# A change to a kernel

A Trainium2 kernel in Tile for eight cores. Each change is traced through the code before it is run; then its result is given, and at the end why.

## The inputs

From the reference program:

~~~python
kernel_name = 'mk_prb_d1_jaxref_r8_384e9b'
_drawn_inputs = setup_float32
def setup_float32(seed: int=0):
    np.random.seed(seed)
    _w = jnp.asarray
    def _L0_attn_setup():
        import math
        import jax, jax.numpy as jnp
        import numpy as np
        B, N, D = (4, 512, 128)
        H, M = (16, 64)
        HD = D // H
        EPS = 1e-06
        def favor_features(data, proj):
            hd = data.shape[-1]
            m = proj.shape[0]
            dn = data / math.sqrt(hd)
            norm_sq = 0.5 * jnp.sum(dn * dn, axis=-1, keepdims=True)
            comb = jnp.einsum('bhnd,md->bhnm', dn, proj) - norm_sq
            comb = comb - jnp.max(comb, axis=-1, keepdims=True)
            return jnp.exp(comb) / math.sqrt(m) + EPS
        key = jax.random.key(0)
        ks = jax.random.split(key, 6)
        x = jax.random.normal(ks[0], (B, N, D), dtype=jnp.float32)
        qkv_w = jax.random.normal(ks[1], (3 * D, D), dtype=jnp.float32) * (1.0 / math.sqrt(D))
        qkv_b = jnp.zeros((3 * D,), dtype=jnp.float32)
        proj_w = jax.random.normal(ks[2], (D, D), dtype=jnp.float32) * (1.0 / math.sqrt(D))
        proj_b = jnp.zeros((D,), dtype=jnp.float32)
        pm = jax.random.normal(ks[3], (M, HD), dtype=jnp.float32)
        pm = pm / jnp.linalg.norm(pm, axis=-1, keepdims=True)
        return {'x': x, 'qkv_w': qkv_w, 'qkv_b': qkv_b, 'proj_w': proj_w, 'proj_b': proj_b, 'projection_matrix': pm}
    _L0_attn_in = _L0_attn_setup()
    def _L0_ffn_setup():
        import jax, jax.numpy as jnp
        import numpy as np
        E = 8
        D = 128
        H = 256
        TOP_K = 2
        key = jax.random.key(0)
        k_x, k_g, k_w1, k_w2 = jax.random.split(key, 4)
        B, S = (4, 256)
        inp = {'input': jax.random.normal(k_x, (B, S, D), dtype=jnp.float32), 'Wg': jax.random.normal(k_g, (D, E), dtype=jnp.float32) * 0.02, 'W1': jax.random.normal(k_w1, (E, D, H), dtype=jnp.float32) * 0.02, 'b1': jnp.zeros((E, H), dtype=jnp.float32), 'W2': jax.random.normal(k_w2, (E, H, D), dtype=jnp.float32) * 0.02, 'b2': jnp.zeros((E, D), dtype=jnp.float32)}
        return inp
    _L0_ffn_in = _L0_ffn_setup()
    _d = {'L0_attn_x': _L0_attn_in['x'], 'L0_attn_qkv_w': _L0_attn_in['qkv_w'], 'L0_attn_qkv_b': _L0_attn_in['qkv_b'], 'L0_attn_proj_w': _L0_attn_in['proj_w'], 'L0_attn_proj_b': _L0_attn_in['proj_b'], 'L0_attn_projection_matrix': _L0_attn_in['projection_matrix'], 'L0_ffn_Wg': _L0_ffn_in['Wg'], 'L0_ffn_W1': _L0_ffn_in['W1'], 'L0_ffn_b1': _L0_ffn_in['b1'], 'L0_ffn_W2': _L0_ffn_in['W2'], 'L0_ffn_b2': _L0_ffn_in['b2']}
    _x0 = _d['L0_attn_x']
    _d['L0_attn_x'] = jax.random.normal(jax.random.fold_in(jax.random.key(0), 1), (8, 1024, 128), dtype=_x0.dtype)
    del _x0
    return _d
def setup_float32(seed=0):
    import zlib
    import numpy as np
    out = dict(_drawn_inputs(seed))
    spreads = {'L0_attn_qkv_b': (0.0, 0.1),
     'L0_attn_proj_b': (0.0, 0.1),
     'L0_ffn_b1': (0.0, 0.538),
     'L0_ffn_b2': (0.0, 0.1)}
    factors = {'L0_attn_projection_matrix': 8.0}
    for name, (base, spread) in spreads.items():
        noise = np.random.default_rng([zlib.crc32(name.encode()), seed]).standard_normal(out[name].shape)
        drawn = base * np.exp(spread * noise) if base else spread * noise
        out[name] = jnp.asarray(drawn.astype(out[name].dtype))
    for name, factor in factors.items():
        out[name] = (out[name] * factor).astype(out[name].dtype)
    return out
def setup_inputs():
    return {k: jnp.asarray(v).astype(jnp.bfloat16) for k, v in setup_float32(0).items()}
~~~

## The kernel

This version passes the check below.

~~~python
import math
import ml_dtypes
import numpy as np
from concourse import bass, mybir
from concourse.libnrt import PhysicalAddress, get_dma_mask_from_physical, logical_to_physical_core_id
BF = mybir.dt.bfloat16
F32 = mybir.dt.float32
ALU = mybir.AluOpType
ACT = mybir.ActivationFunctionType
AX = mybir.AxisListType
PSUM = bass.MemoryType.PSUM
T = 8
EPS = 1e-6
LN_EPS = 1e-5
GROUPS = ((0, 4), (4, 2), (6, 2))
UNSCALED = ((0, 6), (0, 7))
ON_DVE = ((1, 6), (1, 7), (2, 6), (2, 7))
SPLIT_LAST = False
BANKS = 7
ORDER = """
w1a v0 ks3 vc0 lg km3.0 ks0 ks1 R1 ka3.0 w1b kx3.0 km0.1 v1 e8 pk1 km1.1 vc1 ka0.1 pkc1 k8a ka1.1 vsum km3.1 up0.6.1
kx0.1 R2 ka3.1 re0.6.1 ks7 kx3.1 km1.0 sTt kx1.1 sTc ka1.0 km7.1 ks6 b2 kx1.0 vs km0.0 ka7.1 vsc kx7.1 ks5 km6.0 ka0.0
up0.7.0 km5.0 kx0.0 ka6.0 re0.7.0 km6.1 kv0 kv1 kx6.0 ka5.0 km7.0 ks4 kx5.0 ka6.1 km4.1 ka7.0 kx6.1 ks2 km4.0 ka4.1
kx7.0 qp0 kx4.1 km2.0 ka4.0 up0.6.0 qpc0 km2.1 qp1 ka2.0 re0.6.0 km5.1 ka2.1 xs0.1 kx2.0 qs1 ka5.1 kx2.1 qm1.1 kx5.1
xs0.3 qs3 qm1.0 up0.1.0 qpc1 kv2 kv3 qm3.0 re0.1.0 qs0 xs0.5 up0.3.1 qm3.1 kx4.0 qs4 re0.3.1 kv4 qm4.0 kv5 xs0.2 up0.5.1
qm0.1 up0.5.0 re0.5.1 up0.1.1 kv6 qm0.0 re0.5.0 mu0.6.1 kv7 up0.2.1 re0.1.1 qm4.1 up0.2.0 qs2 re0.2.1 qt0 kvq xs0.4 qs7
qm2.1 re0.2.0 po0 dn0.1.1 qm2.0 up0.7.1 xs1.4 up2.6.1 up0.4.1 re0.7.1 c8 dn0.5.1 qc0 qm7.1 qt1 re0.4.1 cs up0.4.0
mu0.7.1 dn0.1.0 csc qc1 re0.4.0 qs5 qm7.0 dn0.6.1 dn0.3.1 qm5.1 qd0.0 mu0.6.0 qm5.0 dn0.2.0 eq0.0.2 dn0.2.1 re2.6.1
mu0.7.0 qt2 dn0.6.0 eq0.0.1 qc2 dn0.4.1 eq0.0.0 qd0.1 xs0.0 eq0.0.3 up1.4.0 up1.6.0 eq0.1.1 dn0.7.0 re1.6.0 up1.6.1
dn0.7.1 eq0.1.0 re1.6.1 xs1.2 up1.7.0 up0.0.0 eq0.1.2 re1.7.0 dn0.5.0 qs6 re0.0.0 up2.7.1 xs1.3 up0.3.0 qm6.1 re1.4.0
dn0.4.0 re0.3.0 up1.2.1 wp re2.7.1 dn0.0.0 re1.2.1 up1.7.1 qm6.0 xs1.0 dn0.3.0 wpc eq0.1.3 up2.3.0 up2.2.1 re1.7.1
up0.0.1 re2.3.0 qt3 nd1 re0.0.1 cst qc3 xs1.1 up1.0.0 re2.2.1 ns1 dn0.0.1 re1.0.0 qd1.0 y0a xs1.5 nd0 rd1 eq1.0.2
up1.1.1 at1 po1 eq1.0.0 dn1.7.1 dn1.6.0 ns0 dn1.7.0 aT1 re1.1.1 up1.5.1 up1.5.0 rd0 eq1.0.1 up2.5.0 dn1.1.1 ac1 dn1.0.0
at0 dn1.2.1 re1.5.0 dn1.6.1 dn1.4.0 re2.5.0 qd1.1 re1.5.1 eq1.0.3 aT0 dn1.5.0 eq1.1.2 up2.7.0 ac0 dn1.5.1 up1.2.0
re2.7.0 pj0 eq1.1.0 up2.6.0 po2 y0 dn2.2.1 eq1.1.1 dn2.6.1 up1.0.1 dn2.5.0 eq1.1.3 dn2.7.0 re2.6.0 up2.0.1 up1.3.0
dn2.7.1 re1.0.1 dn2.6.0 nd2 re2.0.1 re1.3.0 nd3 re1.2.0 ns2 dn1.3.0 up1.3.1 ns3 up1.1.0 up1.4.1 re1.3.1 up2.2.0 rd2
dn1.2.0 re1.4.1 up2.0.0 rd3 up2.4.1 re2.2.0 up2.5.1 at2 dn1.4.1 re2.4.1 dn1.3.1 at3 up2.1.1 re2.5.1 aT2 up2.4.0 re1.1.0
dn1.0.1 ac2 aT3 re2.4.0 dn2.5.1 dn1.1.0 ac3 re2.0.0 pj1 dn2.4.0 re2.1.1 pj2 y1 dn2.0.0 up2.3.1 dn2.1.1 up2.1.0 re2.3.1
dn2.4.1 dn2.0.1 re2.1.0 dn2.2.0 dn2.3.1 dn2.3.0 dn2.1.0 y2
"""
SC = 1.0 / math.sqrt(8.0)
CHUNKS = ((0, 4), (4, 2), (6, 2))
def input_shard_spec():
    return {"L0_attn_x": (("core_a", "core_b", "hbm"), None, None)}
def _constants():
    p = np.arange(128)
    pmask = np.zeros((128, 16))
    pmask[p, p // 8] = 1.0
    tmask = np.zeros((128, 8))
    tmask[np.arange(64), np.arange(64) // 8] = 1.0
    ind = np.zeros((128, 512))
    for h in range(16):
        ind[8 * h, (h % 8) * 64 : (h % 8) * 64 + 64] = -1.0
    cols = {
        "ident": np.eye(128),
        "pmask": pmask,
        "tmask": tmask,
        "tie": np.tile((np.arange(8) * -1e-6)[None, :], (128, 8)),
        "neg": -np.eye(128),
        "ind": ind,
    }
    at, n = {}, 0
    for k, v in cols.items():
        at[k] = (n, n + v.shape[1])
        n += v.shape[1]
    return at, np.concatenate(list(cols.values()), 1).astype(ml_dtypes.bfloat16)
def kernel(tc, ins, outs):
    nc = tc.nc
    out = outs[0]
    x_in = ins["L0_attn_x"]
    at, cval = _constants()
    cdram = nc.inline_tensor(cval, name="consts_bf16")
    sdram = nc.dram_tensor("scores_bounce", [64, 128], BF)
    W1, Wg = ins["L0_ffn_W1"], ins["L0_ffn_Wg"]
    with (
        tc.tile_pool(name="const", bufs=1) as cp,
        tc.tile_pool(name="work", bufs=1) as wp,
        tc.tile_pool(name="fpool", bufs=3) as fp,
        tc.tile_pool(name="small", bufs=4) as sp,
        tc.tile_pool(name="ps_sc", bufs=BANKS, space=PSUM) as psc,
        tc.tile_pool(name="ps_kv", bufs=1, space=PSUM) as pskv,
    ):
        nc.scalar.preload_act_table_set("natural_log_exp_and_others")
        pm = cp.tile([64, 8], BF, name="pm")
        nc.scalar.dma_start(out=pm[:], in_=ins["L0_attn_projection_matrix"][:, :])
        bq = cp.tile([128, 3], BF, name="bq")
        nc.scalar.dma_start(out=bq[:], in_=ins["L0_attn_qkv_b"][:].rearrange("(c o) -> o c", o=128))
        x = wp.tile([128, T, 128], BF, name="x")
        xv = x_in[0, :, :].rearrange("(p t) d -> p t d", t=T)
        for h in range(2):
            nc.sync.dma_start(out=x[:, 4 * h : 4 * h + 4, :], in_=xv[:, 4 * h : 4 * h + 4, :])
        first = at["neg"][0]
        C = cp.tile([128, first], BF, name="C")
        nc.sync.dma_start(out=C[:], in_=cdram[:, 0:first])
        wq = cp.tile([128, 3, 128], BF, name="wq")
        nc.sync.dma_start(out=wq[:], in_=ins["L0_attn_qkv_w"][:, :].rearrange("(c o) d -> o c d", o=128))
        wgraw = cp.tile([128, 2, 8], BF, name="wgraw")
        D = cp.tile([128, cval.shape[1] - first], BF, name="D")
        cc_ = lambda k: C[:, at[k][0] : at[k][1]] if at[k][0] < first else D[:, at[k][0] - first : at[k][1] - first]
        w1raw, w1last = [], []
        for i in range(2):
            es = slice(4 * i, 4 * i + 4)
            wr = cp.tile([128, 4, 256], BF, name=f"w1raw{i}")
            nc.sync.dma_start(out=wr[:], in_=W1[es, :, :].rearrange("e d h -> d e h"))
            wl = cp.tile([128, 4, 256], BF, name=f"w1last{i}")
            nc.sync.dma_start(out=wl[:], in_=W1[es, 127:128, :].rearrange("e d h -> d e h").broadcast_to([128, 4, 256]))
            if i == 0:
                nc.sync.dma_start(out=wgraw[:, 0, :], in_=Wg[:, :])
                nc.sync.dma_start(out=wgraw[:, 1, :], in_=Wg[127:128, :].broadcast_to([128, 8]))
                nc.sync.dma_start(out=D[:], in_=cdram[:, first:])
            w1raw.append(wr)
            w1last.append(wl)
        wp_raw = cp.tile([128, 128], BF, name="wp_raw")
        nc.sync.dma_start(out=wp_raw[:], in_=ins["L0_attn_proj_w"][:, :])
        w2 = cp.tile([128, 16, 128], BF, name="w2")
        nc.sync.dma_start(out=w2[:], in_=ins["L0_ffn_W2"][:, :, :].rearrange("e (c h) d -> h (e c) d", h=128))
        b2rep = cp.tile([64, 128], BF, name="b2rep")
        nc.sync.dma_start(out=b2rep[:], in_=ins["L0_ffn_b2"][:, :].unsqueeze(0).broadcast_to([T, 8, 128]))
        b2blk = cp.tile([65, T, 128], BF, name="b2blk")
        nc.sync.dma_start(
            out=b2blk[64:65, :, :], in_=ins["L0_attn_proj_b"][:].unsqueeze(0).unsqueeze(0).broadcast_to([1, T, 128])
        )
        ident = cc_("ident")
        def bank(name):
            return psc.tile([128, 512], F32, name=name, tag="sc")
        def long_bank(name):
            if BANKS == 8:
                return bank(name)
            return pskv.tile([128, 512], F32, name=name, tag="kv")
        ET = mybir.EngineType
        order = tc.manual_schedule(engines={ET.Pool, ET.PE, ET.DVE, ET.Activation})
        order.__enter__()
        eps_t = cp.tile([128, 1], F32, name="eps_t")
        nc.vector.memset(eps_t[:], LN_EPS)
        ones = cp.tile([128, 128], BF, name="ones")
        nc.vector.memset(ones[:], 1.0)
        xn = wp.tile([128, T, 128], BF, name="xn")
        nc.gpsimd.memset(xn[:, :, 127:128], 1.0)
        qm = cp.tile([128, T, 16, 8], BF, name="qm")
        nc.vector.memset(qm[:], 0.0)
        km = cp.tile([128, T, 16, 8], BF, name="km")
        nc.vector.memset(km[:], 0.0)
        kvq = cp.tile([128, 8, 18], BF, name="kvq")
        nc.vector.memset(kvq[:], 0.0)
        sT = cp.tile([65, 128], BF, name="sT")
        nc.vector.memset(sT[64:65, :], 1.0)
        vaug = cp.tile([128, T, 16, 9], BF, name="vaug")
        nc.gpsimd.memset(vaug[:, :, :, 8:9], 1.0)
        st = wp.tile([128, T, 6], F32, name="st")
        mv = wp.tile([128, T, 2], F32, name="mv")
        rstd = wp.tile([128, T], F32, name="rstd")
        nmr = wp.tile([128, T], F32, name="nmr")
        xT = wp.tile([128, T, 128], BF, name="xT")
        wT = cp.tile([128, 4, 128], BF, name="wT")
        pmt = cp.tile([128, 64], BF, name="pmt")
        pm2 = cp.tile([128, 16, 64], BF, name="pm2")
        warm = bank("warm")
        def warm_up(n):
            for _ in range(n):
                nc.tensor.matmul(warm[:, 0:128], lhsT=ones[:], rhs=ones[:], start=True, stop=True)
        def stats(t):
            nc.vector.bn_stats(out=st[:, t, :], in_=x[:, t, :])
        def aggr(t):
            nc.vector.bn_aggr(out=mv[:, t, :], in_=st[:, t, :])
        def inv(h):
            sl = slice(h * 4, h * 4 + 4)
            nc.scalar.activation(out=rstd[:, sl], in_=mv[:, sl, 1], func=ACT.Ln, bias=eps_t[:])
            nc.scalar.activation(out=rstd[:, sl], in_=rstd[:, sl], func=ACT.Exp, scale=-0.5)
        def shift(h):
            sl = slice(h * 4, h * 4 + 4)
            nc.vector.scalar_tensor_tensor(
                out=nmr[:, sl], in0=mv[:, sl, 0], scalar=-1.0, in1=rstd[:, sl], op0=ALU.mult, op1=ALU.mult
            )
        def norm_act(t):
            nc.scalar.activation(
                out=xn[:, t, 0:127], in_=x[:, t, 0:127], func=ACT.Identity, scale=rstd[:, t : t + 1], bias=nmr[:, t : t + 1]
            )
        def norm(t):
            nc.vector.tensor_scalar(
                out=xn[:, t, 0:127], in0=x[:, t, 0:127], scalar1=mv[:, t, 0:1], scalar2=rstd[:, t : t + 1],
                op0=ALU.subtract, op1=ALU.mult,
            )
        def half_transpose(h):
            xT_ps = bank("xT_ps")[:].bitcast(BF)[:, 0:512].rearrange("p (t n) -> p t n", n=128)
            for t in range(h * 4, h * 4 + 4):
                nc.tensor.transpose(xT_ps[:, t % 4, :], xn[:, t, :], ident)
            return xT_ps
        warm_up(16)
        pmr = cp.tile([64, 16, 8], BF, name="pmr")
        nc.gpsimd.tensor_copy(pmr[:], pm[:].unsqueeze(1).broadcast_to([64, 16, 8]))
        pm_ps = bank("pm_ps")[:, 0:64]
        nc.tensor.matmul(pm_ps, lhsT=pmr[:].rearrange("m r d -> m (r d)"), rhs=ident[0:64, 0:64], start=True, stop=True)
        wqs = cp.tile([128, 3, 128], BF, name="wqs")
        nc.gpsimd.tensor_tensor(
            out=wqs[:, :, 0:127], in0=wq[:, :, 0:127], in1=wq[:, :, 127:128].broadcast_to([128, 3, 127]), op=ALU.subtract
        )
        nc.gpsimd.tensor_copy(wqs[:, :, 127], bq[:])
        wT_ps = bank("wT_ps")[:].bitcast(BF).rearrange("p (c o) -> p c o", o=128)
        for c in range(3):
            nc.tensor.transpose(wT_ps[:, c, :], wqs[:, c, :], ident)
        warm_up(6)
        def pm_blocks(f):
            sl = slice(8 * f, 8 * f + 8)
            nc.gpsimd.tensor_tensor(
                out=pm2[:, sl, :],
                in0=pmt[:].unsqueeze(1).broadcast_to([128, 8, 64]),
                in1=cc_("pmask")[:, sl].unsqueeze(2).broadcast_to([128, 8, 64]),
                op=ALU.mult,
            )
        stats(0)
        for t in range(1, 5):
            stats(t)
            aggr(t - 1)
        inv(0)
        nc.scalar.copy(pmt[:], pm_ps)
        pm_blocks(0)
        pm_blocks(1)
        for t in range(5, 8):
            stats(t)
            aggr(t - 1)
        shift(0)
        norm_act(1)
        norm(0)
        aggr(7)
        inv(1)
        norm(2)
        norm(3)
        nc.scalar.copy(wT[:, 0:3, :], wT_ps[:, 0:3, :])
        tp0 = half_transpose(0)
        shift(1)
        norm_act(6)
        norm(4)
        nc.vector.tensor_copy(xT[:, 0:4, :], tp0)
        norm(5)
        norm(7)
        wg = cp.tile([128, 2, 8], BF, name="wg")
        wg32 = cp.tile([128, 8], F32, name="wg32")
        nc.gpsimd.tensor_tensor(out=wg32[:], in0=wgraw[:, 0, :], in1=wgraw[:, 1, :], op=ALU.subtract)
        nc.gpsimd.tensor_copy(wg[:, 0, :], wg32[:])
        nc.gpsimd.tensor_tensor(out=wg[:, 1, :], in0=wg32[:], in1=wg[:, 0, :], op=ALU.subtract)
        pm2f = pm2[:].rearrange("p j m -> p (j m)")
        xTf = xT[:].rearrange("d t n -> d (t n)")
        kT = wp.tile([128, 1024], BF, name="kT")
        qT = wp.tile([128, 1024], BF, name="qT")
        w1 = [cp.tile([128, 4, 256], BF, name=f"w1{i}") for i in range(2)]
        for i in (1, 0):
            nc.sync.dma_start(out=w1[i][127:128, :, :], in_=ins["L0_ffn_b1"][4 * i : 4 * i + 4, :].unsqueeze(0))
        F = wp.tile([128, T, 8, 128], BF, name="F")
        kmT = wp.tile([128, T, 128], BF, name="kmT")
        lg = wp.tile([128, T, 8], F32, name="lg")
        top = wp.tile([128, T, 8], F32, name="top")
        d8 = wp.tile([128, T, 8], F32, name="d8")
        e8 = wp.tile([128, T, 8], F32, name="e8")
        k8 = wp.tile([128, T, 8], F32, name="k8")
        z8 = wp.tile([128, T], F32, name="z8")
        s8 = wp.tile([128, T, 8], BF, name="s8")
        sB = wp.tile([128, T, 8, 128], BF, name="sB")
        vt = wp.tile([128, 4, 144], F32, name="vt")
        vsum = wp.tile([128, 144], BF, name="vsum")
        vs = wp.tile([128, 144], F32, name="vs")
        c8 = wp.tile([128, 144], BF, name="c8")
        cst = wp.tile([128, 144], F32, name="cst")
        qmT = wp.tile([128, T, 128], BF, name="qmT")
        qmTf = qmT[:].rearrange("p t n -> p (t n)")
        Eq = wp.tile([128, 8, 1024], BF, name="Eq")
        hT = wp.tile([128, 16, 1024], BF, name="hT")
        attnT = wp.tile([128, T, 128], BF, name="attnT")
        y = wp.tile([128, T, 128], BF, name="y")
        y0a = wp.tile([128, 4, 128], F32, name="y0a")
        xs = {}
        ind = cc_("ind")
        va = vaug[:].rearrange("p t h u -> p t (h u)")
        B = {}
        S = {}
        def pk(h):
            B["pk", h] = bank("p_ps")
            mm(B["pk", h][:], wT[:, 1, :], xTf[:, 512 * h : 512 * h + 512])
        def pkc(h):
            nc.scalar.copy(kT[:, 512 * h : 512 * h + 512], B["pk", h][:])
        def lg_():
            S["lg"] = bank("lg_ps")[:, 0:64].rearrange("p (t e) -> p t e", e=8)
            for t in range(T):
                nc.tensor.matmul(S["lg"][:, t, :], lhsT=xT[:, t, :], rhs=wg[:, 0, :], start=True, stop=False)
                nc.tensor.matmul(S["lg"][:, t, :], lhsT=xT[:, t, :], rhs=wg[:, 1, :], start=False, stop=True)
        def mm(out_, lhsT, rhs, start=True, stop=True, **kw):
            nc.tensor.matmul(out_, lhsT=lhsT, rhs=rhs, start=start, stop=stop, skip_group_check=True, **kw)
        pk(0)
        pkc(0)
        tp1 = half_transpose(1)
        nc.vector.tensor_copy(xT[:, 4:8, :], tp1)
        def R1():
            nc.vector.tensor_tensor(out=lg[:], in0=S["lg"], in1=cc_("tie").rearrange("p (t e) -> p t e", e=8), op=ALU.add)
            for t in range(T):
                nc.vector.max(out=top[:, t, :], in_=lg[:, t, :])
            nc.vector.tensor_tensor(out=d8[:], in0=lg[:], in1=top[:, :, 0:1].broadcast_to([128, T, 8]), op=ALU.subtract)
        def e8_():
            nc.scalar.activation(out=e8[:], in_=d8[:], func=ACT.Exp)
        def k8a():
            nc.vector.tensor_tensor(out=k8[:], in0=lg[:], in1=top[:, :, 1:2].broadcast_to([128, T, 8]), op=ALU.is_ge)
        def R2():
            nc.vector.tensor_tensor(out=k8[:], in0=k8[:], in1=e8[:], op=ALU.mult)
            nc.vector.tensor_reduce(out=z8[:], in_=k8[:], op=ALU.add, axis=AX.X)
            nc.vector.reciprocal(out=z8[:], in_=z8[:])
            nc.vector.tensor_tensor(out=s8[:], in0=k8[:], in1=z8[:].unsqueeze(2).broadcast_to([128, T, 8]), op=ALU.mult)
        def sTt():
            S["sT"] = bank("sT_ps")[:].bitcast(BF)[0:64, 0:128]
            nc.tensor.transpose(S["sT"], s8[:].rearrange("p t e -> p (t e)"), ident)
        def sTc():
            nc.vector.tensor_copy(sT[0:64, :], S["sT"])
            nc.sync.dma_start(out=sdram[:, :], in_=sT[0:64, :])
            sv = sdram[:, :].rearrange("(t e) n -> t e n", e=8)
            for h, w in ((0, 2), (1, 4)):
                for i in range(0, 8, w):
                    s4, es = slice(4 * h, 4 * h + 4), slice(i, i + w)
                    nc.sync.dma_start(out=sB[:, s4, es, :], in_=sv[s4, es, :].unsqueeze(0).broadcast_to([128, 4, w, 128]))
        def w1_(i):
            nc.gpsimd.tensor_tensor(out=w1[i][0:127], in0=w1raw[i][0:127], in1=w1last[i][0:127], op=ALU.subtract)
        def vsum_():
            nc.gpsimd.tensor_tensor(out=vt[:], in0=va[:, 0:4, :], in1=va[:, 4:8, :], op=ALU.add)
            nc.gpsimd.tensor_tensor(out=vt[:, 0:2, :], in0=vt[:, 0:2, :], in1=vt[:, 2:4, :], op=ALU.add)
            nc.gpsimd.tensor_tensor(out=vsum[:], in0=vt[:, 0, :], in1=vt[:, 1, :], op=ALU.add)
        def b2():
            nc.gpsimd.tensor_tensor(
                out=b2blk[0:64, :, :],
                in0=b2rep[:].unsqueeze(1).broadcast_to([64, T, 128]),
                in1=cc_("tmask")[0:64, :].unsqueeze(2).broadcast_to([64, T, 128]),
                op=ALU.mult,
            )
        def xs_(h, e):
            xs[h, e] = wp.tile([128, 4, 128], BF, name=f"xs{h}{e}")
            s4 = slice(4 * h, 4 * h + 4)
            nc.gpsimd.tensor_tensor(out=xs[h, e][:], in0=xT[:, s4, :], in1=sB[:, s4, e, :], op=ALU.mult)
        def v(h):
            B["v", h] = bank("v_ps")
            for t in range(4):
                mm(B["v", h][:, t * 128 : t * 128 + 128], xT[:, 4 * h + t, :], wT[:, 2, :])
        def vc(h):
            nc.scalar.copy(
                vaug[:, 4 * h : 4 * h + 4, :, 0:8].rearrange("p t h u -> p (t h) u"),
                B["v", h][:].rearrange("p (x u) -> p x u", u=8),
            )
        def qp(h):
            B["qp", h] = bank("q_ps")
            mm(B["qp", h][:], wT[:, 0, :], xTf[:, 512 * h : 512 * h + 512])
        def qpc(h):
            nc.scalar.copy(qT[:, 512 * h : 512 * h + 512], B["qp", h][:])
        def wp_():
            S["wp"] = bank("wp_ps")[:].bitcast(BF)[:, 0:128]
            nc.tensor.transpose(S["wp"], wp_raw[:], ident)
        def wpc():
            nc.scalar.copy(wT[:, 3, :], S["wp"])
        def heads(b):
            return b[:].rearrange("p (h m) -> p h m", m=64)
        def scores(name, src, t):
            for f in range(2):
                B[name, t, f] = bank("ps_" + name)
            for f in range(2):
                r = slice(64 * f, 64 * f + 64)
                mm(B[name, t, f][:], src[r, t * 128 : t * 128 + 128], pm2f[r, 512 * f : 512 * f + 512], tile_position=(64 * f, 0),
                   stop=(name == "q"))
        def ks(t):
            scores("k", kT, t)
        def km_(t, f):
            nc.vector.tensor_reduce(out=km[:, t, 8 * f : 8 * f + 8, 0], in_=heads(B["k", t, f]), op=ALU.max, axis=AX.X)
        def ka(t, f):
            mm(B["k", t, f][:], cc_("neg"), km[:, t, 8 * f : 8 * f + 8, 0].unsqueeze(2).broadcast_to([128, 8, 64]), start=False)
        def kt(t):
            S["kt", t] = bank("km_ps")[:].bitcast(BF)[:, 0:128]
            nc.tensor.transpose(S["kt", t], km[:, t, :, :].rearrange("p h d -> p (h d)"), ident)
        def kc(t):
            nc.vector.tensor_copy(kmT[:, t, :], S["kt", t])
        def kd(t):
            for f in range(2):
                r = slice(64 * f, 64 * f + 64)
                mm(B["k", t, f][:], kmT[r, t, :], ind[r, :], start=False, tile_position=(64 * f, 0))
        def kx(t, f):
            dst = F[:, t, 4 * f : 4 * f + 4, :].rearrange("p c u -> p (c u)")
            nc.scalar.activation(out=dst, in_=B["k", t, f][:], func=ACT.Exp, scale=SC)
        def kv(t):
            if t == 0:
                B["kv"] = long_bank("kv_ps")
            for c in range(8):
                mm(B["kv"][:, 18 * c : 18 * c + 18], F[:, t, c, :], vaug[:, t, 2 * c : 2 * c + 2, :].rearrange("p h u -> p (h u)"),
                   start=(t == 0 and c == 0), stop=(t == T - 1))
        def vs_():
            B["vs"] = bank("vs_ps")
            mm(B["vs"][:, 0:144], ones[:], vsum[:])
        def vsc():
            nc.scalar.activation(out=vs[:], in_=B["vs"][:, 0:144], func=ACT.Copy, scale=8.0 * EPS)
        def kvq_():
            for hh in range(2):
                r = slice(64 * hh, 64 * hh + 64)
                v3 = lambda a: a.rearrange("p (c u) -> p c u", u=18)[r, :, 9 * hh : 9 * hh + 9]
                nc.vector.tensor_tensor(out=kvq[r, :, 9 * hh : 9 * hh + 9], in0=v3(B["kv"][:, 0:144]), in1=v3(vs[:]), op=ALU.add)
        def c8_():
            nc.vector.tensor_scalar(
                out=c8[:], in0=kvq[:].rearrange("p c u -> p (c u)"), scalar1=8.0 * EPS, scalar2=None, op0=ALU.mult
            )
        def cs():
            B["cs"] = bank("cs_ps")
            mm(B["cs"][:, 0:144], ones[:], c8[:])
        def csc():
            nc.scalar.copy(cst[:], B["cs"][:, 0:144])
        def cst_():
            d = cst[:].rearrange("p (h u) -> p h u", u=9)[:, :, 8]
            nc.gpsimd.tensor_scalar(out=d, in0=d, scalar1=64.0 * EPS, scalar2=None, op0=ALU.add)
        def qs(t):
            scores("q", qT, t)
        def qm_(t, f):
            nc.vector.tensor_reduce(out=qm[:, t, 8 * f : 8 * f + 8, 0], in_=heads(B["q", t, f]), op=ALU.max, axis=AX.X)
        def qt(j):
            S["qt", j] = bank("qm_ps")[:].bitcast(BF)[:, 0:256].rearrange("p (i n) -> p i n", i=2)
            for i in range(2):
                nc.tensor.transpose(S["qt", j][:, i, :], qm[:, 2 * j + i, :, :].rearrange("p h d -> p (h d)"), ident)
        def qc(j):
            nc.vector.tensor_copy(qmT[:, 2 * j : 2 * j + 2, :], S["qt", j])
        def qd(g, a):
            gs = slice(512 * g, 512 * g + 512)
            for q in range(4):
                B["e", g, a, q] = bank("ps_e")
            for q in range(4):
                r = slice(32 * q, 32 * q + 32)
                c = 2 * q + a
                mm(B["e", g, a, q][:], pm2f[r, 128 * c : 128 * c + 128], qT[r, gs], stop=False, tile_position=(32 * q, 0))
            for q in range(4):
                r = slice(32 * q, 32 * q + 32)
                mm(B["e", g, a, q][:], ind[r, 256 * (q % 2) + 128 * a : 256 * (q % 2) + 128 * a + 128], qmTf[r, gs], start=False, tile_position=(32 * q, 0))
        def eq(g, a, q):
            nc.scalar.activation(
                out=Eq[:, 2 * q + a, 512 * g : 512 * g + 512], in_=B["e", g, a, q][:], func=ACT.Exp, scale=SC
            )
        def nd(p):
            w = B["nd", p] = bank("nd")
            for i in range(2):
                ts_ = slice(128 * (2 * p + i), 128 * (2 * p + i) + 128)
                for c in range(8):
                    mm(w[:, 144 * i + 18 * c : 144 * i + 18 * c + 18], Eq[:, c, ts_], kvq[:, c, :], start=(i == 0 and c == 0))
        def ns(p):
            S["ns", p] = sp.tile([128, 2, 16, 9], F32, name="ns")
            nc.vector.tensor_tensor(
                out=S["ns", p][:].rearrange("p i h u -> p i (h u)"), in0=B["nd", p][:, 0:288].rearrange("p (i k) -> p i k", i=2),
                in1=cst[:].unsqueeze(1).broadcast_to([128, 2, 144]), op=ALU.add,
            )
        def rd(p):
            S["rd", p] = sp.tile([128, 2, 16], F32, name="rd")
            nc.vector.reciprocal(out=S["rd", p][:], in_=S["ns", p][:, :, :, 8])
        def at_(p):
            S["at", p] = sp.tile([128, 2, 16, 8], BF, name="at_")
            nc.vector.tensor_tensor(
                out=S["at", p][:], in0=S["ns", p][:, :, :, 0:8], in1=S["rd", p][:].unsqueeze(3).broadcast_to([128, 2, 16, 8]),
                op=ALU.mult,
            )
        def aT(p):
            S["aT", p] = bank("aT")[:].bitcast(BF)[:, 0:256].rearrange("p (i n) -> p i n", i=2)
            for i in range(2):
                nc.tensor.transpose(S["aT", p][:, i, :], S["at", p][:, i, :, :].rearrange("p h u -> p (h u)"), ident)
        def ac(p):
            nc.vector.tensor_copy(attnT[:, 2 * p : 2 * p + 2, :], S["aT", p])
        def cols(g):
            t0, n = GROUPS[g]
            return slice(128 * t0, 128 * t0 + 128 * n)
        def up(g, e, c2):
            t0, n = GROUPS[g]
            h = t0 // 4
            rhs = xTf[:, cols(g)]
            if (h, e) in xs and (g, e) not in UNSCALED and (g, e) not in ON_DVE:
                rhs = xs[h, e][:, t0 - 4 * h : t0 - 4 * h + n, :].rearrange("d t n -> d (t n)")
            B["up", g, e, c2] = bank("hp")
            mm(B["up", g, e, c2][:, 0 : 128 * n], w1[e // 4][:, e % 4, c2 * 128 : c2 * 128 + 128], rhs)
        def re_(g, e, c2):
            t0, n = GROUPS[g]
            src = B["up", g, e, c2][:, 0 : 128 * n]
            dst = hT[:, 2 * e + c2, cols(g)]
            if (g, e) in ON_DVE:
                nc.vector.scalar_tensor_tensor(
                    out=dst.rearrange("h (t n) -> h t n", n=128), in0=src.rearrange("h (t n) -> h t n", n=128), scalar=0.0,
                    in1=sB[:, t0 : t0 + n, e, :], op0=ALU.max, op1=ALU.mult,
                )
            else:
                nc.scalar.activation(out=dst, in_=src, func=ACT.Relu)
        def mu(g, e, c2):
            t0, n = GROUPS[g]
            dst = hT[:, 2 * e + c2, cols(g)].rearrange("h (t n) -> h t n", n=128)
            nc.gpsimd.tensor_tensor(out=dst, in0=dst, in1=sB[:, t0 : t0 + n, e, :], op=ALU.mult)
        acc = {}
        def po(g):
            t0, n = GROUPS[g]
            for i in range(n):
                first = i == 0 or (SPLIT_LAST and g == 1 and i == 2)
                if first:
                    b = long_bank("po") if i == 0 and g < 2 else bank("po")
                    k = 0
                acc[t0 + i] = b[:, 128 * k : 128 * k + 128]
                B["po", t0 + i] = (b, k)
                k += 1
                mm(acc[t0 + i], sT[:], b2blk[:, t0 + i, :], start=first, stop=False)
        def dn(g, e, c2):
            t0, n = GROUPS[g]
            for t in range(t0, t0 + n):
                mm(acc[t], hT[:, 2 * e + c2, 128 * t : 128 * t + 128], w2[:, 2 * e + c2, :], start=False, stop=False)
        def tiles(t0, n):
            b, k = B["po", t0]
            return b[:, 128 * k : 128 * (k + n)].rearrange("p (t d) -> p t d", d=128)
        def y0a_():
            nc.vector.tensor_tensor(out=y0a[:], in0=tiles(0, 4), in1=x[:, 0:4, :], op=ALU.add)
        def pj(g):
            t0, n = GROUPS[g]
            if g == 0:
                B["pj"] = bank("pj")
            for i in range(n):
                dst = B["pj"][:, 128 * i : 128 * i + 128] if g == 0 else acc[t0 + i]
                mm(dst, attnT[:, t0 + i, :], wT[:, 3, :], start=(g == 0 and i == 0))
        def y_(g):
            if g == 0:
                nc.vector.tensor_tensor(
                    out=y[:, 0:4, :], in0=B["pj"][:].rearrange("p (t d) -> p t d", d=128), in1=y0a[:], op=ALU.add
                )
            else:
                t0 = GROUPS[g][0]
                nc.vector.tensor_tensor(out=y[:, t0 : t0 + 2, :], in0=tiles(t0, 2), in1=x[:, t0 : t0 + 2, :], op=ALU.add)
        def rs(g):
            mm(tiles(6, 2).rearrange("p t d -> p (t d)"), ident, x[:, 6:8, :].rearrange("p t d -> p (t d)"), start=False)
        def y1b():
            nc.scalar.copy(y[:, 6:8, :], tiles(6, 2))
        fixed = {
            "lg": lg_, "R1": R1, "e8": e8_, "k8a": k8a, "R2": R2, "sTt": sTt, "sTc": sTc, "vsum": vsum_, "b2": b2, "wp": wp_, "wpc": wpc,
            "vs": vs_, "vsc": vsc, "kvq": kvq_, "c8": c8_, "cs": cs, "csc": csc, "cst": cst_, "y0a": y0a_, "y1b": y1b,
            "w1a": lambda: w1_(0), "w1b": lambda: w1_(1),
        }
        indexed = {
            "v": v, "vc": vc, "qp": qp, "qpc": qpc, "pk": pk, "pkc": pkc, "ks": ks, "km": km_, "ka": ka, "kt": kt, "kc": kc, "kd": kd, "kx": kx, "kv": kv, "qs": qs,
            "qm": qm_, "qt": qt, "qc": qc, "qd": qd, "eq": eq, "nd": nd, "ns": ns, "rd": rd, "at": at_, "aT": aT, "ac": ac,
            "xs": xs_, "up": up, "re": re_, "mu": mu, "po": po, "dn": dn, "pj": pj, "y": y_, "rs": rs,
        }
        for name in ORDER.split():
            if name in fixed:
                fixed[name]()
            else:
                key = name.rstrip("0123456789.")
                indexed[key](*[int(i) for i in name[len(key) :].split(".")])
        order.__exit__(None, None, None)
        every = wp.tile([128, 8, T * 128], BF, name="every")
        ov = out[:, :, :].rearrange("r (p t) d -> p r (t d)", t=T)
        with tc.collective(replica_groups=[list(range(8))], shared_outs=[every[:]], sems=len(CHUNKS)) as cc:
            for arm in tc.SwitchCoreId([mybir.EngineType.Pool, mybir.EngineType.SP]):
                rank = arm.logical % 8
                base = arm.logical - rank
                n4 = arm.node_id_4
                me = arm.pa.phys
                dst = logical_to_physical_core_id(base, n4, trn_type="TRN2")
                pa = PhysicalAddress.from_phys(dst)
                if not rank:
                    cc.wait_entry_barrier(synchronizes=[every[:]])
                for k, (t0, n) in enumerate(CHUNKS):
                    fs = slice(t0 * 128, (t0 + n) * 128)
                    if rank:
                        cc.remote_dma(
                            every[:, rank, fs], y[:].rearrange("p t d -> p (t d)")[:, fs], remote_sem=cc.sems[k],
                            pid=pa.pnc, routing_id=pa.rid, dma_engine_mask=get_dma_mask_from_physical(me, dst),
                        )
                    else:
                        total = 0
                        for r in range(1, 8):
                            ph = logical_to_physical_core_id(base + r, n4, trn_type="TRN2")
                            total += bin(get_dma_mask_from_physical(ph, dst)).count("1")
                        cc.wait_inc(cc.sems[k], total, acquire=[every[:, :, fs]])
                        nc.sync.dma_start(out=ov[:, 0, fs], in_=y[:].rearrange("p t d -> p (t d)")[:, fs])
                        nc.sync.dma_start(out=ov[:, 1:8, fs], in_=every[:, 1:8, fs])
~~~

## The check

Each version is built for the chip and then run in the instruction-level simulator with its race detector on. The run must end, and the outputs must be finite and agree with the reference within bounds. A version can fail by a data race, a semaphore race, a deadlock, NaN or inf, wrong values, a read of memory that it has not written, or a refusal by the build. The simulator fills memory that was never written with NaN and refuses most reads of bytes that still belong to an earlier tile. Tile gives a tile its slot at its first write; tiles of one tag take their slots in the order in which the code first writes them, while other ready work may be reordered; a deadlock over slots is found when the kernel is built. The race detector takes semaphore waits and drains, with what follows from them, as order. Queue order serves between TensorE's matmuls and transposes, except in the row-tile case below; on another engine it does not order a compute instruction's write after an earlier compute instruction's read, whatever the distance. It also counts as data races, when nothing orders them, two engines on one PSUM bank and 32-partition quadrant, reads included; two matmuls from different row tiles of one tiling mode into one bank and quadrant; and two Pool instructions in which different Q7 cores both read or both write the same 16 partitions, the cores being counted from each operand's start partition. A wait on an engine's compute instruction covers its earlier compute instructions. Most reads of SBUF or PSUM bytes last written under another tensor's name are refused, padding included.

## Change 1, to the kernel above

~~~diff
--- before.py
+++ after.py
@@ -81,20 +81,22 @@
         tc.tile_pool(name="ps_kv", bufs=1, space=PSUM) as pskv,
     ):
         nc.scalar.preload_act_table_set("natural_log_exp_and_others")
-        pm = cp.tile([64, 8], BF, name="pm")
-        nc.scalar.dma_start(out=pm[:], in_=ins["L0_attn_projection_matrix"][:, :])
-        bq = cp.tile([128, 3], BF, name="bq")
-        nc.scalar.dma_start(out=bq[:], in_=ins["L0_attn_qkv_b"][:].rearrange("(c o) -> o c", o=128))
         x = wp.tile([128, T, 128], BF, name="x")
         xv = x_in[0, :, :].rearrange("(p t) d -> p t d", t=T)
         for h in range(2):
             nc.sync.dma_start(out=x[:, 4 * h : 4 * h + 4, :], in_=xv[:, 4 * h : 4 * h + 4, :])
+        wq = cp.tile([128, 3, 128], BF, name="wq")
+        nc.sync.dma_start(out=wq[:], in_=ins["L0_attn_qkv_w"][:, :].rearrange("(c o) d -> o c d", o=128))
         first = at["neg"][0]
         C = cp.tile([128, first], BF, name="C")
         nc.sync.dma_start(out=C[:], in_=cdram[:, 0:first])
-        wq = cp.tile([128, 3, 128], BF, name="wq")
-        nc.sync.dma_start(out=wq[:], in_=ins["L0_attn_qkv_w"][:, :].rearrange("(c o) d -> o c d", o=128))
+        pm = cp.tile([64, 8], BF, name="pm")
+        nc.sync.dma_start(out=pm[:], in_=ins["L0_attn_projection_matrix"][:, :])
+        bq = cp.tile([128, 3], BF, name="bq")
+        nc.sync.dma_start(out=bq[:], in_=ins["L0_attn_qkv_b"][:].rearrange("(c o) -> o c", o=128))
         wgraw = cp.tile([128, 2, 8], BF, name="wgraw")
+        nc.sync.dma_start(out=wgraw[:, 0, :], in_=Wg[:, :])
+        nc.sync.dma_start(out=wgraw[:, 1, :], in_=Wg[127:128, :].broadcast_to([128, 8]))
         D = cp.tile([128, cval.shape[1] - first], BF, name="D")
         cc_ = lambda k: C[:, at[k][0] : at[k][1]] if at[k][0] < first else D[:, at[k][0] - first : at[k][1] - first]
         w1raw, w1last = [], []
@@ -105,8 +107,6 @@
             wl = cp.tile([128, 4, 256], BF, name=f"w1last{i}")
             nc.sync.dma_start(out=wl[:], in_=W1[es, 127:128, :].rearrange("e d h -> d e h").broadcast_to([128, 4, 256]))
             if i == 0:
-                nc.sync.dma_start(out=wgraw[:, 0, :], in_=Wg[:, :])
-                nc.sync.dma_start(out=wgraw[:, 1, :], in_=Wg[127:128, :].broadcast_to([128, 8]))
                 nc.sync.dma_start(out=D[:], in_=cdram[:, first:])
             w1raw.append(wr)
             w1last.append(wl)
@@ -187,9 +187,7 @@
             return xT_ps
         warm_up(16)
         pmr = cp.tile([64, 16, 8], BF, name="pmr")
-        nc.gpsimd.tensor_copy(pmr[:], pm[:].unsqueeze(1).broadcast_to([64, 16, 8]))
         pm_ps = bank("pm_ps")[:, 0:64]
-        nc.tensor.matmul(pm_ps, lhsT=pmr[:].rearrange("m r d -> m (r d)"), rhs=ident[0:64, 0:64], start=True, stop=True)
         wqs = cp.tile([128, 3, 128], BF, name="wqs")
         nc.gpsimd.tensor_tensor(
             out=wqs[:, :, 0:127], in0=wq[:, :, 0:127], in1=wq[:, :, 127:128].broadcast_to([128, 3, 127]), op=ALU.subtract
@@ -198,6 +196,7 @@
         wT_ps = bank("wT_ps")[:].bitcast(BF).rearrange("p (c o) -> p c o", o=128)
         for c in range(3):
             nc.tensor.transpose(wT_ps[:, c, :], wqs[:, c, :], ident)
+        nc.tensor.matmul(pm_ps, lhsT=pmr[:].rearrange("m r d -> m (r d)"), rhs=ident[0:64, 0:64], start=True, stop=True)
         warm_up(6)
         def pm_blocks(f):
             sl = slice(8 * f, 8 * f + 8)
@@ -212,16 +211,17 @@
             stats(t)
             aggr(t - 1)
         inv(0)
-        nc.scalar.copy(pmt[:], pm_ps)
-        pm_blocks(0)
-        pm_blocks(1)
         for t in range(5, 8):
             stats(t)
             aggr(t - 1)
+        nc.vector.tensor_copy(pmr[:], pm[:].unsqueeze(1).broadcast_to([64, 16, 8]))
         shift(0)
         norm_act(1)
         norm(0)
         aggr(7)
+        nc.scalar.copy(pmt[:], pm_ps)
+        pm_blocks(0)
+        pm_blocks(1)
         inv(1)
         norm(2)
         norm(3)
~~~

### Trace

1. The diff, hunk by hunk.
   - Hunk 1: `pm` and `bq` loads move from the scalar queue to sync, after `C`. `wq` is loaded before `C`. Both `wgraw` loads move ahead of `D`'s allocation.
   - Hunk 2: the old `wgraw` loads are removed. The `D` load stays under `i == 0`.
   - Hunk 3: the Pool copy into `pmr` and the `pm_ps` matmul are removed. `bank("pm_ps")` stays.
   - Hunk 4: the `pm_ps` matmul is placed after the three `wT_ps` transposes.
   - Hunk 5: `pmr` is now written by `nc.vector.tensor_copy` after `aggr(6)`. `nc.scalar.copy(pmt[:], pm_ps)` and the two `pm_blocks` calls move after `aggr(7)`.

2. Loads. `pm` is [64, 8] from the whole projection matrix, `bq` is [128, 3], and `wq` is [128, 3, 128]; shapes and dtypes are unchanged, so no cast is asked of a sync DMA. Does any reader come before its load? `wqs` reads `wq` and `bq` well below. `ident` is a slice of `C`, loaded above its first use. All these loads are closed by their position in the code, from which Tile derives the semaphore waits.

3. `wgraw`. `wgraw[:, 0, :]` and `wgraw[:, 1, :]` are each written once, before the loop. The first reader is the `wg32` subtract, after `norm(7)`. Both halves are covered. `D` is still allocated before its load, and `tie`, at columns 152 to 160, still falls in `C`, since `neg` starts at 128+16+8+8 = 160.

4. PSUM banks. The tag `sc` has 7 slots. First writes in code order were `warm`, `pm_ps`, `wT_ps`; now they are `warm`, `wT_ps`, `pm_ps`, then `xT_ps`. Do the longer lives exhaust the slots? At most four of these early banks are live before `pk(0)`, and the `xT_ps` write needs no slot from `pm_ps`. The second `warm_up(6)` writes `warm` again, in its own bank. No slot shortage arises here.

5. `pmt`. Writer: `nc.scalar.copy(pmt[:], pm_ps)`. Readers: `pm_blocks(0)` and `pm_blocks(1)`, both after it. `pm2` is first read by `ks3` through `pm2f`, inside ORDER, later than both blocks. On the Activation queue the copy now follows `inv(0)` and `norm_act(1)` and precedes `inv(1)`. None of those is needed to produce `pm_ps`. This move closes.

6. `pmr`. Who writes it before `lhsT=pmr[:].rearrange("m r d -> m (r d)")`? The old line `nc.gpsimd.tensor_copy(pmr[:], ...)` stood directly below the allocation and is gone. The only remaining writer is `nc.vector.tensor_copy(pmr[:], pm[:]...)`. It stands after the loop `for t in range(5, 8)`, whereas the matmul stands before `warm_up(6)`, before `stats(0)`. In traced order the read of `pmr` is therefore first and the write second.

7. Could the engines still run the copy first, being on different queues? Dependencies come from the access history in tracing order. At the matmul, `pmr` has no earlier writer, so no read-after-write edge exists. When the copy is traced, it finds an earlier reader and gets a write-after-read edge: DVE waits for the PE matmul. So the edge points the wrong way on every schedule; the copy cannot overtake the read. The pool `const` has `bufs=1`, and `pmr` is its own tag, so no previous `pmr` contents exist either.

8. What does the matmul find? A tile gets its slot at its first write, and here the read precedes it. Either the builder objects to a read of an unwritten tile, or the matmul reads fill bytes. All 64 rows by 128 columns of `pmr` would be NaN, spreading to `pm_ps`, `pmt`, `pm2` and every score. The root fault is the same: an operand never written. How the builder handles the slotless read is not printed.

9. The new copy's own legality: DVE, SBUF to SBUF, bf16, one tensor input, output [64, 16, 8] against a broadcast [64, 16, 8]. It is legal. Its DVE neighbours `aggr(6)` and `shift(0)` touch `mv`, `st`, `nmr` and `rstd`, with no overlap with `pmr` or `pm`.

10. Weighing. The load moves, bank order and `pmt` move all close. The `pmr` read before its only write is certain on every schedule and comes very early, ahead of any output. The forecast is a read of never-written memory; a NaN report or a build-time slot complaint would be another face of the same fault.

Verdict before the run: it reads memory that it has not written, or goes out of bounds (chance of passing: 2 in 100).

### Result

The version read memory that it had not written, or went out of bounds.

~~~text
concourse.bass_interp.WorkerFailure: Worker process crashed during simulation: 1 (exit code 1), 2 (exit code 1), 3 (exit code 1), 4 (exit code 1), 5 (exit code 1), 6 (exit code 1), 7 (exit code 1), 8 (exit code 1)
Worker 1 raised RuntimeError: Attempt to read data for sbuf tensor pmr_188 (id: 37) accessed memory that's uninitialized
(The other workers' errors are in this exception's `raised`, and on stderr.)
~~~

## Trying a fix

Step 6 found it: `pmr_188` in the message is tile `pmr`, read by the `pm_ps` matmul before its only writer. The repair must trace the copy first; moving the matmul directly below it keeps the copy on DVE after `aggr(6)` and the matmul behind the transposes.

~~~diff
--- before.py
+++ after.py
@@ -197,5 +197,4 @@
         for c in range(3):
             nc.tensor.transpose(wT_ps[:, c, :], wqs[:, c, :], ident)
-        nc.tensor.matmul(pm_ps, lhsT=pmr[:].rearrange("m r d -> m (r d)"), rhs=ident[0:64, 0:64], start=True, stop=True)
         warm_up(6)
         def pm_blocks(f):
@@ -216,4 +215,5 @@
             aggr(t - 1)
         nc.vector.tensor_copy(pmr[:], pm[:].unsqueeze(1).broadcast_to([64, 16, 8]))
+        nc.tensor.matmul(pm_ps, lhsT=pmr[:].rearrange("m r d -> m (r d)"), rhs=ident[0:64, 0:64], start=True, stop=True)
         shift(0)
         norm_act(1)
~~~

The matmul now finds the DVE copy as its writer and waits for it. First writes under tag `sc` stay `warm`, `wT_ps`, `pm_ps`, `xT_ps`, well within 7 slots. A cycle is the new risk: the copy needs only `pm` and earlier statistics, the matmul precedes `nc.scalar.copy(pmt[:], pm_ps)`, and nothing before the copy waits for that. A second hidden fault seems unlikely, since values are unchanged. Chance of passing: 93 in 100.

The patched version passed the check.

The run confirms that the matmul placed directly behind the DVE copy passes the whole check, with the moved loads and the later `pmt` copy in place; the patched version was not run on a chip. The patch cures the fault by giving the read a writer. It gives up only the matmul's place ahead of `warm_up(6)`. By the code, tracing the copy above the old matmul would mend it too, at the cost of the copy's place after `aggr(6)`.

## Why change 1 failed

The deciding rule is the check's refusal of a read of memory that was not written, together with Tile's drawing of dependencies in traced order. Before the change, the Pool copy into `pmr` stood above the matmul, so the read waited for its writer.

A chip would be harmed too: by the code, the matmul would take whatever bytes SBUF held, and `pmt`, `pm2` and all scores derive from it (not run on a chip).

The trace in hindsight. Step 6 decided it by finding that the only writer of `pmr` stands after its reader; step 7 rightly turned the edge around. Step 8 was wrong in allowing only two outcomes, an objection by the builder or fill bytes spreading NaN into the scores: the build went through, and the simulator refused the read itself. The patched version carries the moved loads, the later `pmt` copy and the same `sc` tag, so those moves pass this check together.

To carry over. When a change moves a producer to a later place or a consumer to an earlier one, on whatever engine, find each consumer of that tile and confirm that it still comes after the write in code order, since Tile draws dependencies from that order.
